# Retaining an odd number of row groups: one more group kept in SBUF and turned on the tensor engine, with a mixed pair in the second product

A Trainium2 kernel in raw Bass, reviewed for correctness before it was run.

## The reference

~~~python
import numpy as np
import jax
import jax.numpy as jnp
def _softmax(x, axis=-1):
    return jax.nn.softmax(x, axis=axis)
def _gelu(x):
    return jax.nn.gelu(x, approximate=True)
def _silu(x):
    return jax.nn.silu(x)
def _sigmoid(x):
    return jax.nn.sigmoid(x)
def _layernorm(x, axis=-1, eps=1e-05):
    m = jnp.mean(x, axis=axis, keepdims=True)
    v = jnp.var(x, axis=axis, keepdims=True)
    return (x - m) / jnp.sqrt(v + eps)
def _scatter_add(tgt, idx, src, axis=0):
    return tgt.at[idx].add(src)
def _segment_sum(src, seg, n):
    return jax.ops.segment_sum(src, seg, n)
kernel_name = 'mk_adj_preln_d1_adj_r2_b00a43'
def setup_inputs(seed: int=0):
    np.random.seed(seed)
    _w = jnp.asarray
    def _rec_inputs():
        import jax
        import jax.numpy as jnp
        _gk = jax.random.key(seed)
        x = 0.0001732 + 1 * jax.random.normal(jax.random.fold_in(_gk, 1), (5120, 64), jnp.float32)
        _a = jax.random.bernoulli(jax.random.fold_in(_gk, 2), 0.00078125, (5120, 5120))
        _af = _a.astype(jnp.float32)
        _af = _af * jax.random.uniform(jax.random.fold_in(_gk, 3), (5120, 5120), jnp.float32, 0.05, 0.02)
        adj = _af
        return (x, adj)
    x, adj = _rec_inputs()
    def _L0_gnn_setup():
        import jax, jax.numpy as jnp
        import numpy as np
        N_USERS = 2048
        N_ITEMS = 3072
        EMB = 64
        LN_EPS = 1e-05
        key = jax.random.key(seed)
        ks = jax.random.split(key, 10)
        N = N_USERS + N_ITEMS
        ego = jax.random.normal(ks[0], (N, EMB), jnp.float32)
        adj = (jax.random.uniform(ks[1], (N, N), jnp.float32) < 0.01).astype(jnp.float32) * 0.02
        xav = float(np.sqrt(6.0 / (EMB + EMB)))
        W_u = jax.random.uniform(ks[2], (EMB, EMB), jnp.float32, -xav, xav)
        W_i = jax.random.uniform(ks[3], (EMB, EMB), jnp.float32, -xav, xav)
        diag_u = jax.random.uniform(ks[4], (N_USERS,), jnp.float32, 0.99, 1.01)
        diag_i = jax.random.uniform(ks[5], (N_ITEMS,), jnp.float32, 0.99, 1.01)
        par_u = jax.random.uniform(ks[6], (2,), jnp.float32, 0.0, 0.99)
        par_i = jax.random.uniform(ks[7], (2,), jnp.float32, 0.0, 0.99)
        ln_gamma = jnp.ones((EMB,), jnp.float32)
        ln_beta = jnp.zeros((EMB,), jnp.float32)
        return {'ego_embeddings': ego, 'adj': adj, 'W_u': W_u, 'diag_u': diag_u, 'par_u': par_u, 'W_i': W_i, 'diag_i': diag_i, 'par_i': par_i, 'ln_gamma': ln_gamma, 'ln_beta': ln_beta}
    _L0_gnn_all = _L0_gnn_setup()
    _L0_gnn_in = {k: v for k, v in _L0_gnn_all.items() if k in ('W_u', 'diag_u', 'par_u', 'W_i', 'diag_i', 'par_i', 'ln_gamma', 'ln_beta')}
    del _L0_gnn_all
    return {'x': x, 'adj': adj, 'L0_gnn_W_u': _L0_gnn_in['W_u'], 'L0_gnn_diag_u': _L0_gnn_in['diag_u'], 'L0_gnn_par_u': _L0_gnn_in['par_u'], 'L0_gnn_W_i': _L0_gnn_in['W_i'], 'L0_gnn_diag_i': _L0_gnn_in['diag_i'], 'L0_gnn_par_i': _L0_gnn_in['par_i'], 'L0_gnn_ln_gamma': _L0_gnn_in['ln_gamma'], 'L0_gnn_ln_beta': _L0_gnn_in['ln_beta']}
def reference(x, adj, L0_gnn_W_u, L0_gnn_diag_u, L0_gnn_par_u, L0_gnn_W_i, L0_gnn_diag_i, L0_gnn_par_i, L0_gnn_ln_gamma, L0_gnn_ln_beta):
    import jax
    import jax.numpy as jnp
    def _L0_gnn_ref(ego_embeddings, adj, W_u, diag_u, par_u, W_i, diag_i, par_i, ln_gamma, ln_beta):
        import jax, jax.numpy as jnp
        import numpy as np
        N_USERS = 2048
        N_ITEMS = 3072
        EMB = 64
        LN_EPS = 1e-05
        nu = diag_u.shape[0]
        res = ego_embeddings
        ego_u = ego_embeddings[:nu]
        ego_i = ego_embeddings[nu:]
        u = par_u[0] * par_u[1] * (diag_u[:, None] * ego_u @ W_u) + ego_u
        i = par_i[0] * par_i[1] * (diag_i[:, None] * ego_i @ W_i) + ego_i
        e = jnp.concatenate([u, i], axis=0)
        h = adj @ (adj.T @ e)
        mu = jnp.mean(h, axis=-1, keepdims=True)
        var = jnp.var(h, axis=-1, keepdims=True)
        out = (h - mu) * jax.lax.rsqrt(var + LN_EPS) * ln_gamma + ln_beta + res
        return out
    h = jnp.maximum(_layernorm(x, axis=-1), 0.0)
    x = x + _L0_gnn_ref(h, adj, L0_gnn_W_u, L0_gnn_diag_u, L0_gnn_par_u, L0_gnn_W_i, L0_gnn_diag_i, L0_gnn_par_i, L0_gnn_ln_gamma, L0_gnn_ln_beta)
    return x
_drawn_inputs = setup_inputs
def setup_inputs(seed=0):
    import zlib
    import numpy as np
    out = dict(_drawn_inputs(seed))
    spreads = {'L0_gnn_ln_gamma': (1.0, 0.2), 'L0_gnn_ln_beta': (0.0, 0.1)}
    factors = {'L0_gnn_diag_u': 8.0, 'L0_gnn_W_i': 2.767, 'L0_gnn_diag_i': 8.0}
    for name, (base, spread) in spreads.items():
        noise = np.random.default_rng([zlib.crc32(name.encode()), seed]).standard_normal(out[name].shape)
        drawn = base * np.exp(spread * noise) if base else spread * noise
        out[name] = jnp.asarray(drawn.astype(out[name].dtype))
    for name, factor in factors.items():
        out[name] = (out[name] * factor).astype(out[name].dtype)
    return out
~~~

## The kernel before

This version passed the check below.

~~~python
import concourse.bass as bass
from concourse import mybir
from contextlib import ExitStack
def gnn_layer_kernel(nc, x, adj, W_u, diag_u, par_u, W_i, diag_i, par_i, gamma, beta, out):
    fp32 = mybir.dt.float32
    ALU = mybir.AluOpType
    ACT = mybir.ActivationFunctionType
    AX = mybir.AxisListType
    P = 128
    Q = 32
    NQ = P // Q
    N, D = x.shape
    BANK = 512
    ROWS = BANK
    GROUPS = N // ROWS
    PAIRS = GROUPS // 2
    RB = ROWS // P
    WIDTH = 2 * BANK
    PANELS = N // WIDTH
    BLOCKS = WIDTH // P
    SEG = WIDTH // NQ
    RETAINED = 4
    RPAIRS = RETAINED // 2
    SPAIRS = PAIRS - RPAIRS
    RING = 6
    HELD_BACK = RETAINED - 1
    HELD_TILES = BLOCKS // 2
    EARLY = 4
    FIRST_LAG = 4
    USER_GROUPS = diag_u.shape[0] // ROWS
    USER_PAIRS = USER_GROUPS // 2
    USER_BLOCKS = USER_GROUPS * RB
    ALL_BLOCKS = GROUPS * RB
    UB = 2 * RB
    EPS = 1e-5
    ctx = ExitStack()
    with ctx:
        def sb(name, shape, dt=fp32):
            return ctx.enter_context(nc.sbuf_tensor(name, shape, dt))
        def pb(name, shape, dt=fp32):
            return ctx.enter_context(nc.psum_tensor(name, shape, dt))
        def sem(name):
            return ctx.enter_context(nc.semaphore(name))
        panel = sb("panel", [P, GROUPS, RB * WIDTH])
        x_sb = sb("x_sb", [P, ALL_BLOCKS, D])
        e_sb = sb("e_sb", [P, ALL_BLOCKS, D])
        at_ring = sb("at_ring", [P, RING, 2, ROWS])
        tT_sb = sb("tT_sb", [D, WIDTH])
        t_blocks = sb("t_blocks", [P, BLOCKS, D])
        t_strided = sb("t_strided", [P, BLOCKS, D])
        ident = sb("ident", [P, P])
        w_blk = sb("w_blk", [P, 2, P])
        c_blk = sb("c_blk", [P, P])
        cg_blk = sb("cg_blk", [P, P])
        diag_sb = sb("diag_sb", [P, ALL_BLOCKS])
        par_sb = sb("par_sb", [P, 2, 2])
        par_product = sb("par_product", [P, 2, 1])
        gamma_sb = sb("gamma_sb", [P, D])
        beta_sb = sb("beta_sb", [P, D])
        eps_sb = sb("eps_sb", [P, 1])
        root_warm = sb("root_warm", [P, 1])
        stats = sb("stats", [P, 2 * PAIRS, 5, UB])
        h_ps = [pb(f"h_ps{k}", [P, BANK]) for k in range(PAIRS)]
        tT_ps = pb("tT_ps", [P, BANK])
        tr_ps = [pb(f"tr_ps{k}", [P, BANK]) for k in range(2)]
        x_in = [sem(f"x_in{u}") for u in range(PAIRS)]
        diag_in = sem("diag_in")
        affine_in = sem("affine_in")
        w_in = sem("w_in")
        w_zeroed = sem("w_zeroed")
        eps_ready = sem("eps_ready")
        ident_ready = sem("ident_ready")
        c_ready = sem("c_ready")
        centred = sem("centred")
        squared = sem("squared")
        summed = sem("summed")
        rooted = sem("rooted")
        normed = sem("normed")
        root_warmed = sem("root_warmed")
        ego_ready = sem("ego_ready")
        ego_turned = sem("ego_turned")
        egoT_ready = sem("egoT_ready")
        y_ready = sem("y_ready")
        res_summed = sem("res_summed")
        res_ready = sem("res_ready")
        e_ready = sem("e_ready")
        h_zeroed = sem("h_zeroed")
        natural_in = [sem(f"natural_in{g}") for g in range(GROUPS)]
        second_in = [sem(f"second_in{g}") for g in range(GROUPS)]
        t_summed = sem("t_summed")
        tr_filled = sem("tr_filled")
        tr_emptied = sem("tr_emptied")
        tT_ready = sem("tT_ready")
        t_turned = sem("t_turned")
        t_ready = sem("t_ready")
        at_filled = sem("at_filled")
        at_used = sem("at_used")
        h_summed = sem("h_summed")
        hT_ready = sem("hT_ready")
        h_turned = sem("h_turned")
        out_ready = sem("out_ready")
        last_out_ready = sem("last_out_ready")
        out_normed = sem("out_normed")
        out_scaled = sem("out_scaled")
        stored = sem("stored")
        vstep = sem("vstep")
        pstep = sem("pstep")
        def slot_natural(g):
            return panel[:, g, :].rearrange("p (r c) -> p r c", r=RB)
        def slot_columns(g, b):
            return slot_natural(g)[:, :, b * P:(b + 1) * P]
        def slots_second(k, b, halves):
            pair = panel[:, 2 * k + halves.start:2 * k + halves.stop, :].rearrange("p g (m c b) -> p (g m) c b", c=Q, b=BLOCKS)
            return pair[:, :, :, b]
        def work(g, k):
            return panel[:, g, k * BANK:(k + 1) * BANK]
        def rows64(ap):
            return ap.rearrange("p (n d) -> p n d", d=D)
        def by_group(bank):
            return bank[:, :].rearrange("p (r h d) -> p h r d", h=2, d=D)
        def per_row(ap):
            return ap.rearrange("p (n o) -> p n o", o=1).to_broadcast([P, UB, D])
        def per_column(ap):
            return ap.rearrange("p (o d) -> p o d", o=1).to_broadcast([P, UB, D])
        def unit(t, u):
            return t[:, u * UB:(u + 1) * UB, :]
        def load_natural(eng, g, p):
            src = adj[g * ROWS:(g + 1) * ROWS, bass.ds(p * WIDTH, WIDTH)]
            eng.dma_start(slot_natural(g), src.rearrange("(p r) c -> p r c", p=P)).then_inc(natural_in[g], 16)
        def load_second(eng, g, p, quadrants):
            for q in quadrants:
                src = adj[g * ROWS:(g + 1) * ROWS, bass.ds(p * WIDTH + q * SEG, SEG)]
                dst = panel[q * Q:(q + 1) * Q, g, :].rearrange("p (m c) -> p m c", c=SEG)
                eng.dma_start(dst, src.rearrange("(m p) c -> p m c", p=Q)).then_inc(second_in[g], 16)
        EGO_SLOT = GROUPS - 1
        OUT_SLOT = 0
        block = ctx.enter_context(nc.Block())
        @block.sync
        def _(sp):
            def load_x(u):
                src = x[u * 2 * ROWS:(u + 1) * 2 * ROWS, :].rearrange("(g p r) d -> p g (r d)", p=P, r=RB)
                dst = unit(x_sb, u).rearrange("p (g r) d -> p g (r d)", r=RB)
                sp.dma_start(dst, src).then_inc(x_in[u], 16)
            load_x(0)
            load_natural(sp, 0, 0)
            sp.wait_ge(w_zeroed, 1)
            for s, W in enumerate((W_u, W_i)):
                for half in range(2):
                    sp.dma_start(w_blk[half * D:(half + 1) * D, s, half * D:(half + 1) * D], W[:, :]).then_inc(w_in, 16)
            for u in range(1, PAIRS):
                load_x(u)
            for g in range(1, GROUPS):
                if g == EGO_SLOT:
                    sp.wait_ge(e_ready, PAIRS)
                load_natural(sp, g, 0)
            def second_half_of_queue(p):
                for g in range(RETAINED, GROUPS):
                    sp.wait_ge(t_summed, p * GROUPS + (g + 1))
                    load_second(sp, g, p, range(0, NQ // 2))
            with sp.Fori(0, PANELS - 1) as p:
                second_half_of_queue(p)
                for g in range(GROUPS):
                    if g < RETAINED:
                        sp.wait_ge(h_summed, p * RPAIRS + (g // 2 + 1))
                    else:
                        sp.wait_ge(at_filled, p * (SPAIRS * BLOCKS) + (g // 2 - RPAIRS + 1) * BLOCKS)
                    load_natural(sp, g, p + 1)
            second_half_of_queue(PANELS - 1)
            for k in range(PAIRS):
                if k < PAIRS - 1:
                    sp.wait_ge(out_ready, k + 1)
                for half in range(2):
                    if k == PAIRS - 1:
                        sp.wait_ge(last_out_ready, half + 1)
                    g = 2 * k + half
                    dst = out[g * ROWS:(g + 1) * ROWS, :].rearrange("(p r) d -> p (r d)", p=P)
                    src = x_sb[:, g * RB:(g + 1) * RB, :].rearrange("p r d -> p (r d)")
                    sp.dma_start(dst, src).then_inc(stored, 16)
            sp.wait_ge(stored, 16 * 2 * PAIRS)
        @block.gpsimd
        def _(pool):
            pool.memset(w_blk[:, :, :], 0.0).then_inc(w_zeroed, 1)
            pool.memset(ident[:, :], 0.0).then_inc(pstep, 1)
            pool.wait_ge(pstep, 1)
            pool.affine_select(out=ident[:, :], in_=ident[:, :], compare_op=ALU.not_equal, fill=1.0,
                               base=0, pattern=[[-1, P]], channel_multiplier=1).then_inc(ident_ready, 1)
            for u in range(PAIRS):
                pool.wait_ge(ego_ready, u + 1)
                pool.tensor_tensor(unit(x_sb, u), unit(x_sb, u), unit(e_sb, u), ALU.add).then_inc(res_summed, 1)
            pool.wait_ge(affine_in, 16 * 2)
            for u in range(PAIRS):
                pool.wait_ge(res_summed, u + 1)
                pool.tensor_tensor(unit(x_sb, u), unit(x_sb, u), per_column(beta_sb[:, :]),
                                   ALU.add).then_inc(res_ready, 1)
            pool.memset(c_blk[:, :], 0.0).then_inc(pstep, 1)
            pool.wait_ge(pstep, 2)
            for half in range(2):
                pool.memset(c_blk[half * D:(half + 1) * D, half * D:(half + 1) * D], -1.0 / D).then_inc(pstep, 1)
            pool.wait_ge(pstep, 4)
            pool.wait_ge(ident_ready, 1)
            pool.tensor_tensor(c_blk[:, :], c_blk[:, :], ident[:, :], ALU.add).then_inc(pstep, 1)
            pool.wait_ge(pstep, 5)
            pool.tensor_tensor(cg_blk[:, :].rearrange("p (h d) -> p h d", h=2),
                               c_blk[:, :].rearrange("p (h d) -> p h d", h=2),
                               gamma_sb[:, :].rearrange("p (o d) -> p o d", o=1).to_broadcast([P, 2, D]),
                               ALU.mult).then_inc(c_ready, 1)
            for k in range(PAIRS - 1):
                c = rows64(work(OUT_SLOT, k % 2))
                pool.wait_ge(out_normed, 2 * k + 2)
                pool.tensor_tensor(c, c, per_column(gamma_sb[:, :]), ALU.mult).then_inc(out_scaled, 1)
                pool.wait_ge(out_scaled, k + 1)
                pool.tensor_tensor(unit(x_sb, k), unit(x_sb, k), c, ALU.add).then_inc(out_ready, 1)
        @block.scalar
        def _(act):
            for n, par in enumerate((par_u, par_i)):
                act.dma_start(par_sb[:, n, :], par.rearrange("(o n) -> o n", o=1).to_broadcast([P, 2])).then_inc(diag_in, 16)
            for blocks, diag in ((slice(0, USER_BLOCKS), diag_u), (slice(USER_BLOCKS, ALL_BLOCKS), diag_i)):
                act.dma_start(diag_sb[:, blocks].rearrange("p (g r) -> p g r", r=RB),
                              diag.rearrange("(g p r) -> p g r", p=P, r=RB)).then_inc(diag_in, 16)
            act.wait_ge(eps_ready, 1)
            nc.scalar.activation(root_warm[:, :], eps_sb[:, :], ACT.Sqrt).then_inc(root_warmed, 1)
            def squares(n):
                act.wait_ge(centred, n + 1)
                slot = EGO_SLOT if n < PAIRS else OUT_SLOT
                nc.scalar.activation(work(slot, 2 + n % 2), work(slot, n % 2), ACT.Square).then_inc(squared, 1)
            def root(n):
                act.wait_ge(summed, n + 1)
                nc.scalar.activation(stats[:, n, 3, :], stats[:, n, 2, :], ACT.Sqrt,
                                     bias=eps_sb[:, 0:1], scale=1.0 / D).then_inc(rooted, 1)
            def egoT_copy(u):
                act.wait_ge(ego_turned, u + 1)
                if u >= 2:
                    act.wait_ge(y_ready, u - 1)
                nc.scalar.activation(work(EGO_SLOT, 4 + u % 2), h_ps[u][:, :], ACT.Copy).then_inc(egoT_ready, 1)
            for u in range(PAIRS):
                squares(u)
                if u >= 2:
                    egoT_copy(u - 1)
                root(u)
                act.wait_ge(normed, u + 1)
                nc.scalar.activation(unit(e_sb, u), rows64(work(EGO_SLOT, u % 2)), ACT.Relu).then_inc(ego_ready, 1)
                if u == 0:
                    egoT_copy(0)
            egoT_copy(PAIRS - 1)
            for t, v in ((gamma_sb, gamma), (beta_sb, beta)):
                act.dma_start(t[:, :], v.rearrange("(o n) -> o n", o=1).to_broadcast([P, D])).then_inc(affine_in, 16)
            def slot_back(p, g, blocks=range(BLOCKS)):
                for b in blocks:
                    n = g * BLOCKS + b
                    act.wait_ge(tr_filled, p * (RETAINED * BLOCKS) + (n + 1))
                    src = tr_ps[n % 2][:, :].rearrange("c (r s p) -> c s p r", r=RB, s=RB)
                    dst = slot_columns(g, b).rearrange("c s (p r) -> c s p r", r=RB)
                    nc.scalar.activation(dst, src, ACT.Copy).then_inc(tr_emptied, 1)
            def load_second_half(p, g):
                act.wait_ge(t_summed, p * GROUPS + (g + 1))
                load_second(act, g, p, range(NQ // 2, NQ))
            with act.Fori(0, PANELS) as p:
                for g in range(HELD_BACK):
                    slot_back(p, g)
                slot_back(p, HELD_BACK, range(HELD_TILES))
                for g in range(RETAINED, GROUPS - 1):
                    load_second_half(p, g)
                act.wait_ge(t_summed, p * GROUPS + GROUPS)
                nc.scalar.activation(tT_sb[:, BANK:WIDTH], tT_ps[D:P, :], ACT.Copy).then_inc(tT_ready, 1)
                slot_back(p, HELD_BACK, range(HELD_TILES, BLOCKS))
                load_second_half(p, GROUPS - 1)
            def squares_h(k):
                n = PAIRS + k
                act.wait_ge(h_turned, k + 1)
                for half in range(2):
                    for r in range(RB):
                        j = half * RB + r
                        last = nc.scalar.activation(work(OUT_SLOT, 2)[:, j * D:(j + 1) * D],
                                                    by_group(tr_ps[k % 2])[:, half, r, :], ACT.Square,
                                                    accum_out=stats[:, n, 2, j:j + 1])
                last.then_inc(squared, 1)
                act.wait_ge(squared, n + 1)
                nc.scalar.activation(stats[:, n, 3, :], stats[:, n, 2, :], ACT.Sqrt,
                                     bias=eps_sb[:, 0:1], scale=1.0 / D).then_inc(rooted, 1)
            def hT_copy(k):
                if k < RPAIRS:
                    act.wait_ge(h_summed, (PANELS - 1) * RPAIRS + k + 1)
                else:
                    act.wait_ge(at_used, (PANELS - 1) * (SPAIRS * BLOCKS) + (k - RPAIRS + 1) * BLOCKS)
                if k >= 2:
                    act.wait_ge(h_turned, k - 1)
                nc.scalar.activation(work(OUT_SLOT, 4 + k % 2), h_ps[k][:, :], ACT.Copy).then_inc(hT_ready, 1)
            for k in range(PAIRS + 1):
                if k < PAIRS:
                    hT_copy(k)
                if 1 <= k < PAIRS:
                    squares_h(k - 1)
            n = 2 * PAIRS - 1
            act.wait_ge(h_turned, PAIRS)
            nc.scalar.activation(work(OUT_SLOT, 3).rearrange("p (h r d) -> p h r d", h=2, d=D),
                                 by_group(tr_ps[(PAIRS - 1) % 2]), ACT.Square).then_inc(squared, 1)
            act.wait_ge(summed, PAIRS + 1)
            nc.scalar.activation(stats[:, n, 3, :], stats[:, n, 2, :], ACT.Sqrt,
                                 bias=eps_sb[:, 0:1], scale=1.0 / D).then_inc(rooted, 1)
        @block.vector
        def _(dve):
            chain = [0]
            def link(ins):
                chain[0] += 1
                ins.then_inc(vstep, 1)
                dve.wait_ge(vstep, chain[0])
            nc.vector.memset(eps_sb[:, :], EPS).then_inc(eps_ready, 1)
            def centre(n, src, dst):
                link(nc.vector.reduce_sum(stats[:, n, 0, :], src, axis=AX.X))
                link(nc.vector.tensor_scalar(stats[:, n, 1, :], stats[:, n, 0, :], -1.0 / D, None, ALU.mult))
                nc.vector.tensor_tensor(dst, src, per_row(stats[:, n, 1, :]), ALU.add).then_inc(centred, 1)
            def square_sum(n, slot):
                dve.wait_ge(squared, n + 1)
                nc.vector.reduce_sum(stats[:, n, 2, :], rows64(work(slot, 2 + n % 2)), axis=AX.X).then_inc(summed, 1)
            def norm(n, slot):
                dve.wait_ge(rooted, n + 1)
                link(nc.vector.reciprocal(stats[:, n, 4, :], stats[:, n, 3, :]))
                c = rows64(work(slot, n % 2))
                return nc.vector.tensor_tensor(c, c, per_row(stats[:, n, 4, :]), ALU.mult)
            def e_rows(u):
                dve.wait_ge(y_ready, u + 1)
                y = rows64(h_ps[u][:, :])
                scaled = rows64(work(EGO_SLOT, 6))
                if u:
                    dve.wait_ge(e_ready, u)
                link(nc.vector.tensor_tensor(scaled, y, per_row(diag_sb[:, u * UB:(u + 1) * UB]), ALU.mult))
                dve.wait_ge(res_summed, u + 1)
                nc.vector.tensor_tensor(unit(e_sb, u), unit(e_sb, u), scaled, ALU.add).then_inc(e_ready, 1)
                nc.vector.memset(h_ps[u][:, :], 0.0).then_inc(h_zeroed, 1)
            for u in range(PAIRS + 1):
                if u < PAIRS:
                    dve.wait_ge(x_in[u], 16)
                    if u >= 2:
                        dve.wait_ge(ego_ready, u - 1)
                    centre(u, unit(x_sb, u), rows64(work(EGO_SLOT, u % 2)))
                    square_sum(u, EGO_SLOT)
                    norm(u, EGO_SLOT).then_inc(normed, 1)
                if u == 0:
                    dve.wait_ge(diag_in, 16 * 4)
                    link(nc.vector.tensor_tensor(par_product[:, :, :], par_sb[:, :, 0:1], par_sb[:, :, 1:2], ALU.mult))
                    for n, blocks in enumerate((slice(0, USER_BLOCKS), slice(USER_BLOCKS, ALL_BLOCKS))):
                        link(nc.vector.tensor_scalar(diag_sb[:, blocks], diag_sb[:, blocks], par_product[:, n, :],
                                                     None, ALU.mult))
                    e_rows(0)
                if u >= 2:
                    e_rows(u - 1)
            def take_tT(p):
                dve.wait_ge(t_summed, p * GROUPS + GROUPS)
                nc.vector.tensor_copy(tT_sb[:, 0:BANK], tT_ps[0:D, :]).then_inc(tT_ready, 1)
                take_t(p, 0, t_blocks)
            def take_t(p, n, t):
                dve.wait_ge(t_turned, 2 * p + (n + 1))
                nc.vector.tensor_copy(t[:, :, :], rows64(tT_ps[:, :])).then_inc(t_ready, 1)
            def wait_second(p, g):
                dve.wait_ge(second_in[g], p * (16 * NQ) + 16 * NQ)
            def turn_second(p, k, b, halves=slice(0, 2)):
                n = (k - RPAIRS) * BLOCKS + b
                if n >= RING:
                    dve.wait_ge(at_used, p * (SPAIRS * BLOCKS) + (n + 1 - RING))
                turned = nc.vector.transpose(at_ring[:, n % RING, halves, :].rearrange("p g (m c) -> p (g m) c", c=Q),
                                             slots_second(k, b, halves))
                if halves.stop == 2:
                    turned.then_inc(at_filled, 1)
            with dve.Fori(0, PANELS - 1) as p:
                take_tT(p)
                for k in range(RPAIRS, PAIRS):
                    wait_second(p, 2 * k)
                    wait_second(p, 2 * k + 1)
                    for b in range(BLOCKS):
                        if (k, b) == (RPAIRS, EARLY):
                            take_t(p, 1, t_strided)
                        turn_second(p, k, b)
            def scaled_rows(n, bank, half, dst):
                rstd = stats[:, n, 4, half * RB:(half + 1) * RB].rearrange("p (r o) -> p r o", o=1)
                return nc.vector.tensor_tensor(dst.rearrange("p (h r) d -> p h r d", h=2)[:, half, :, :],
                                               by_group(bank)[:, half, :, :], rstd.to_broadcast([P, RB, D]), ALU.mult)
            def norm_h(k):
                n = PAIRS + k
                dve.wait_ge(rooted, n + 1)
                link(nc.vector.reciprocal(stats[:, n, 4, :], stats[:, n, 3, :]))
                if k >= 2:
                    dve.wait_ge(out_ready, k - 1)
                for half in range(2):
                    scaled_rows(n, tr_ps[k % 2], half, rows64(work(OUT_SLOT, k % 2))).then_inc(out_normed, 1)
            last = PANELS - 1
            take_tT(last)
            for k in range(RPAIRS, PAIRS - 1):
                wait_second(last, 2 * k)
                wait_second(last, 2 * k + 1)
                if k == RPAIRS + 1:
                    norm_h(0)
                for b in range(BLOCKS):
                    if (k, b) == (RPAIRS, EARLY):
                        take_t(last, 1, t_strided)
                    turn_second(last, k, b)
            norm_h(1)
            for half in range(2):
                wait_second(last, 2 * k + 2 + half)
                for b in range(RING // 2):
                    turn_second(last, PAIRS - 1, b, slice(half, half + 1))
            for b in range(RING // 2, BLOCKS):
                turn_second(last, PAIRS - 1, b)
            for k in range(2, PAIRS - 1):
                norm_h(k)
            n = 2 * PAIRS - 1
            dve.wait_ge(squared, n + 1)
            nc.vector.reduce_sum(stats[:, n, 2, :], rows64(work(OUT_SLOT, 3)), axis=AX.X).then_inc(summed, 1)
            dve.wait_ge(rooted, n + 1)
            link(nc.vector.reciprocal(stats[:, n, 4, :], stats[:, n, 3, :]))
            dve.wait_ge(h_turned, PAIRS + 1)
            dve.wait_ge(res_ready, PAIRS)
            for half in range(2):
                g = GROUPS - 2 + half
                link(scaled_rows(n, tT_ps, half, rows64(work(OUT_SLOT, 6))))
                nc.vector.tensor_tensor(x_sb[:, g * RB:(g + 1) * RB, :], x_sb[:, g * RB:(g + 1) * RB, :],
                                        rows64(work(OUT_SLOT, 6))[:, half * RB:(half + 1) * RB, :],
                                        ALU.add).then_inc(last_out_ready, 1)
        @block.tensor
        def _(pe):
            def turn_ego(u):
                pe.wait_ge(ego_ready, u + 1)
                for j in range(RB):
                    last = nc.tensor.transpose(h_ps[u][:, j * P:(j + 1) * P],
                                               e_sb[:, u * UB + 2 * j:u * UB + 2 * j + 2, :], ident[:, :])
                last.then_inc(ego_turned, 1)
            def times_W(u):
                pe.wait_ge(egoT_ready, u + 1)
                for j in range(RB):
                    last = nc.tensor.matmul(h_ps[u][:, j * P:(j + 1) * P],
                                            work(EGO_SLOT, 4 + u % 2)[:, j * P:(j + 1) * P],
                                            w_blk[:, 0 if u < USER_PAIRS else 1, :], start=True, stop=True)
                last.then_inc(y_ready, 1)
            def turn_tiles(p, g, blocks):
                for b in blocks:
                    n = g * BLOCKS + b
                    if n >= 2:
                        pe.wait_ge(tr_emptied, p * (RETAINED * BLOCKS) + (n - 1))
                    for rb in range(RB):
                        last = nc.tensor.transpose(tr_ps[n % 2][:, rb * P:(rb + 1) * P],
                                                   slot_columns(g, b)[:, rb, :], ident[:, :])
                    last.then_inc(tr_filled, 1)
            def tiles_beside(g):
                if 1 <= g <= HELD_BACK:
                    return g - 1, range(BLOCKS)
                if g == RETAINED:
                    return HELD_BACK, range(HELD_TILES)
                return None, ()
            def sum_t(p, g, turned, blocks):
                pe.wait_ge(natural_in[g], p * 16 + 16)
                for rb in range(RB):
                    for half in range(2):
                        last = nc.tensor.matmul(tT_ps[half * D:(half + 1) * D, :], e_sb[:, g * RB + rb, :],
                                                slot_natural(g)[:, rb, half * BANK:(half + 1) * BANK],
                                                start=(g == 0 and rb == 0),
                                                stop=(g == GROUPS - 1 and rb == RB - 1))
                    if rb == RB - 1:
                        last.then_inc(t_summed, 1)
                    turn_tiles(p, turned, blocks[len(blocks) * rb // RB:len(blocks) * (rb + 1) // RB])
            def turn_t(columns):
                for b in range(BLOCKS):
                    last = nc.tensor.transpose(tT_ps[:, b * D:(b + 1) * D], columns(b), ident[0:D, 0:D])
                last.then_inc(t_turned, 1)
            def finish_t(p):
                turn_tiles(p, HELD_BACK, range(HELD_TILES, HELD_TILES + 1))
                pe.wait_ge(tT_ready, 2 * p + 2)
                turn_tiles(p, HELD_BACK, range(HELD_TILES + 1, HELD_TILES + 2))
                turn_t(lambda b: tT_sb[:, b * P:(b + 1) * P])
                turn_tiles(p, HELD_BACK, range(HELD_TILES + 2, BLOCKS))
            def rows_of_h(k):
                pe.wait_ge(hT_ready, k + 1)
                if k >= 2:
                    pe.wait_ge(out_normed, 2 * (k - 1))
                if k == 0:
                    pe.wait_ge(c_ready, 1)
                rows = work(OUT_SLOT, 4 + k % 2).rearrange("d (p r) -> d r p", r=RB)
                for matrix, bank in ((c_blk, tr_ps[k % 2]), (cg_blk, tT_ps))[:1 if k < PAIRS - 1 else 2]:
                    for rb in range(RB):
                        last = nc.tensor.matmul(bank[:, rb * P:(rb + 1) * P], rows[:, rb, :], matrix[:, :],
                                                start=True, stop=True)
                    last.then_inc(h_turned, 1)
            def sum_h(p, k, between=None):
                if k == 0:
                    pe.wait_ge(t_ready, 2 * p + 1)
                if k == RPAIRS:
                    pe.wait_ge(t_ready, 2 * p + 2)
                if k < RPAIRS:
                    pe.wait_ge(tr_emptied, p * (RETAINED * BLOCKS) + (2 * k + 2) * BLOCKS)
                for b in range(BLOCKS):
                    if b == BLOCKS // 2 and between is not None:
                        rows_of_h(between)
                    n = (k - RPAIRS) * BLOCKS + b
                    if k >= RPAIRS:
                        pe.wait_ge(at_filled, p * (SPAIRS * BLOCKS) + (n + 1))
                    for half in range(2):
                        if k < RPAIRS:
                            t, tile = t_blocks, slot_columns(2 * k + half, b)
                        else:
                            t, tile = t_strided, at_ring[:, n % RING, half, :]
                        last = nc.tensor.matmul(h_ps[k][half * D:(half + 1) * D, :], t[:, b, :], tile,
                                                start=False, stop=True, skip_group_check=True)
                    if k >= RPAIRS:
                        last.then_inc(at_used, 1)
                if k < RPAIRS:
                    last.then_inc(h_summed, 1)
                if k == 0:
                    turn_t(lambda b: tT_sb[:, :].rearrange("d (c b) -> d c b", b=BLOCKS)[:, :, b])
            pe.wait_ge(ident_ready, 1)
            turn_ego(0)
            pe.wait_ge(w_in, 16 * 4)
            times_W(0)
            for g in range(GROUPS):
                if 1 <= g < PAIRS:
                    turn_ego(g)
                if 2 <= g <= PAIRS:
                    times_W(g - 1)
                if g % 2 == 0:
                    pe.wait_ge(e_ready, g // 2 + 1)
                sum_t(0, g, *tiles_beside(g - FIRST_LAG))
            finish_t(0)
            pe.wait_ge(h_zeroed, PAIRS)
            with pe.Fori(0, PANELS - 1) as p:
                for k in range(PAIRS):
                    sum_h(p, k)
                for g in range(GROUPS):
                    sum_t(p + 1, g, *tiles_beside(g))
                finish_t(p + 1)
            for k in range(PAIRS):
                sum_h(PANELS - 1, k, k - 1 if k else None)
            rows_of_h(PAIRS - 1)
_INS = ['x', 'adj', 'L0_gnn_W_u', 'L0_gnn_diag_u', 'L0_gnn_par_u', 'L0_gnn_W_i', 'L0_gnn_diag_i',
        'L0_gnn_par_i', 'L0_gnn_ln_gamma', 'L0_gnn_ln_beta']
_OUTS = [((5120, 64), 'float32')]
def kernel(**inputs):
    import numpy as _np
    import concourse.bacc as _bacc
    from concourse import mybir as _mybir
    from concourse.bass_utils import run_bass_kernel_spmd as _run
    nc = _bacc.Bacc("TRN2", target_bir_lowering=False, num_devices=1,
                    dynamic_dma_scratch_size=1024)
    arrays, args = {}, []
    for name in _INS:
        a = _np.ascontiguousarray(inputs[name])
        arrays[f"in_{name}_dram"] = a
        args.append(nc.dram_tensor(f"in_{name}_dram", a.shape, _mybir.dt.from_np(a.dtype), kind="ExternalInput").ap())
    for i, (shape, dtype) in enumerate(_OUTS):
        dt = _mybir.dt.from_np(_np.dtype(dtype))
        args.append(nc.dram_tensor(f"out_{i}_dram", shape, dt, kind="ExternalOutput").ap())
    gnn_layer_kernel(nc, *args)
    r = _run(nc, [arrays], core_ids=[0])
    return r.results[0]["out_0_dram"]
~~~

## The change

The kernel reads each adjacency panel once for `adj.T @ e`. For the second product it either turns the tiles already in SBUF on the tensor engine (retained groups) or reloads them and turns them with 32x32 vector transposes (streamed groups). The change raises the retained groups from four to five, so group 4 is no longer loaded twice per panel. Pair 2 becomes mixed: its first half takes `t_blocks` and the turned slot, its second half takes `t_strided` and the ring. The first panel starts turning tiles one group earlier so that the extra group fits before the panel ends.

~~~diff
--- before.py
+++ after.py
@@ -18,16 +18,16 @@
     WIDTH = 2 * BANK
     PANELS = N // WIDTH
     BLOCKS = WIDTH // P
     SEG = WIDTH // NQ
-    RETAINED = 4
+    RETAINED = 5
     RPAIRS = RETAINED // 2
     SPAIRS = PAIRS - RPAIRS
     RING = 6
     HELD_BACK = RETAINED - 1
     HELD_TILES = BLOCKS // 2
     EARLY = 4
-    FIRST_LAG = 4
+    FIRST_LAG = 3
     USER_GROUPS = diag_u.shape[0] // ROWS
     USER_PAIRS = USER_GROUPS // 2
     USER_BLOCKS = USER_GROUPS * RB
     ALL_BLOCKS = GROUPS * RB
@@ -159,10 +159,12 @@
                     load_second(sp, g, p, range(0, NQ // 2))
             with sp.Fori(0, PANELS - 1) as p:
                 second_half_of_queue(p)
                 for g in range(GROUPS):
-                    if g < RETAINED:
+                    if g < 2 * RPAIRS:
                         sp.wait_ge(h_summed, p * RPAIRS + (g // 2 + 1))
+                    elif g < RETAINED:
+                        sp.wait_ge(at_used, p * (SPAIRS * BLOCKS) + BLOCKS)
                     else:
                         sp.wait_ge(at_filled, p * (SPAIRS * BLOCKS) + (g // 2 - RPAIRS + 1) * BLOCKS)
                     load_natural(sp, g, p + 1)
             second_half_of_queue(PANELS - 1)
@@ -352,9 +354,14 @@
                 dve.wait_ge(t_turned, 2 * p + (n + 1))
                 nc.vector.tensor_copy(t[:, :, :], rows64(tT_ps[:, :])).then_inc(t_ready, 1)
             def wait_second(p, g):
                 dve.wait_ge(second_in[g], p * (16 * NQ) + 16 * NQ)
-            def turn_second(p, k, b, halves=slice(0, 2)):
+            def second_halves(k):
+                return slice(max(RETAINED - 2 * k, 0), 2)
+            def wait_pair(p, k):
+                for half in range(second_halves(k).start, 2):
+                    wait_second(p, 2 * k + half)
+            def turn_second(p, k, b, halves):
                 n = (k - RPAIRS) * BLOCKS + b
                 if n >= RING:
                     dve.wait_ge(at_used, p * (SPAIRS * BLOCKS) + (n + 1 - RING))
                 turned = nc.vector.transpose(at_ring[:, n % RING, halves, :].rearrange("p g (m c) -> p (g m) c", c=Q),
@@ -363,14 +370,13 @@
                     turned.then_inc(at_filled, 1)
             with dve.Fori(0, PANELS - 1) as p:
                 take_tT(p)
                 for k in range(RPAIRS, PAIRS):
-                    wait_second(p, 2 * k)
-                    wait_second(p, 2 * k + 1)
+                    wait_pair(p, k)
                     for b in range(BLOCKS):
                         if (k, b) == (RPAIRS, EARLY):
                             take_t(p, 1, t_strided)
-                        turn_second(p, k, b)
+                        turn_second(p, k, b, second_halves(k))
             def scaled_rows(n, bank, half, dst):
                 rstd = stats[:, n, 4, half * RB:(half + 1) * RB].rearrange("p (r o) -> p r o", o=1)
                 return nc.vector.tensor_tensor(dst.rearrange("p (h r) d -> p h r d", h=2)[:, half, :, :],
                                                by_group(bank)[:, half, :, :], rstd.to_broadcast([P, RB, D]), ALU.mult)
@@ -384,23 +390,22 @@
                     scaled_rows(n, tr_ps[k % 2], half, rows64(work(OUT_SLOT, k % 2))).then_inc(out_normed, 1)
             last = PANELS - 1
             take_tT(last)
             for k in range(RPAIRS, PAIRS - 1):
-                wait_second(last, 2 * k)
-                wait_second(last, 2 * k + 1)
+                wait_pair(last, k)
                 if k == RPAIRS + 1:
                     norm_h(0)
                 for b in range(BLOCKS):
                     if (k, b) == (RPAIRS, EARLY):
                         take_t(last, 1, t_strided)
-                    turn_second(last, k, b)
+                    turn_second(last, k, b, second_halves(k))
             norm_h(1)
             for half in range(2):
                 wait_second(last, 2 * k + 2 + half)
                 for b in range(RING // 2):
                     turn_second(last, PAIRS - 1, b, slice(half, half + 1))
             for b in range(RING // 2, BLOCKS):
-                turn_second(last, PAIRS - 1, b)
+                turn_second(last, PAIRS - 1, b, slice(0, 2))
             for k in range(2, PAIRS - 1):
                 norm_h(k)
             n = 2 * PAIRS - 1
             dve.wait_ge(squared, n + 1)
@@ -482,18 +487,18 @@
                 if k == 0:
                     pe.wait_ge(t_ready, 2 * p + 1)
                 if k == RPAIRS:
                     pe.wait_ge(t_ready, 2 * p + 2)
-                if k < RPAIRS:
-                    pe.wait_ge(tr_emptied, p * (RETAINED * BLOCKS) + (2 * k + 2) * BLOCKS)
+                if 2 * k < RETAINED:
+                    pe.wait_ge(tr_emptied, p * (RETAINED * BLOCKS) + min(2 * k + 2, RETAINED) * BLOCKS)
                 for b in range(BLOCKS):
                     if b == BLOCKS // 2 and between is not None:
                         rows_of_h(between)
                     n = (k - RPAIRS) * BLOCKS + b
                     if k >= RPAIRS:
                         pe.wait_ge(at_filled, p * (SPAIRS * BLOCKS) + (n + 1))
                     for half in range(2):
-                        if k < RPAIRS:
+                        if 2 * k + half < RETAINED:
                             t, tile = t_blocks, slot_columns(2 * k + half, b)
                         else:
                             t, tile = t_strided, at_ring[:, n % RING, half, :]
                         last = nc.tensor.matmul(h_ps[k][half * D:(half + 1) * D, :], t[:, b, :], tile,
~~~

## The check

The check is the build for the chip, then a run in the instruction-level simulator with its race detector on. The run must end, and the outputs must be finite and agree with the reference within bounds. The ways it can end:

A. it passes
B. a data race: two accesses to the same memory (SBUF, PSUM or DRAM) that nothing orders, a PSUM bank conflict among them
C. a semaphore race: a wait that different increments can meet, or an increment or clear that is not ordered with a wait and can change what the wait sees
D. deadlock or hang: instructions wait on each other for ever, whether the build finds the cycle, the simulator stops, or the run times out
E. NaN or inf turns up in an output or on the way
F. wrong values: finite, but they differ from the reference by more than the check allows
G. a read of memory that was never written or still holds another tile's data, or an access out of bounds
H. the build refuses the kernel: no space, an operand or instruction that the hardware rules do not allow, or a check of the builder such as low-precision accumulation
I. the chip stops the program with an error

## The review, before the run

With the new constants, GROUPS=10, PAIRS=5, RETAINED=5, RPAIRS=2, SPAIRS=3, HELD_BACK=4 and BLOCKS=8.

**Slot 4, now retained.**
- PE reads it in `sum_t(p,4)`. It turns the slot beside group 5 (beside group 8 in panel 0) and in `finish_t`. ACT writes it back after `tr_filled`.
- `sum_h` at k=2 waits for `tr_emptied` ≥ 40p + min(6,5)·8 = 40p+40, which covers all eight written-back blocks.
- The next natural load waits for `at_used` ≥ 24p+8. That is the last half-1 matmul of pair 2, and the half-0 reads of slot 4 come earlier in PE order.
- No second load touches slot 4, because both queues start at RETAINED=5.

**Slot 5.** `second_halves(2)` is `slice(1,2)`, so DVE waits only for `second_in[5]` and reads `panel[:, 5:6]`. The natural reload waits for `at_filled` ≥ 24p+8, the eight pair-2 transposes. `halves.stop == 2` holds, so each still increments. Groups 6–7 and 8–9 wait for 16 and 24.

**Ring.** Half 0 of the ring is unwritten for pair 2. PE takes `slot_columns` there because 2·2+0 < 5. Pairs 3 and 4 write both halves. The `at_used` throttle still counts 24 per panel. Reuse across panels is ordered through `take_tT`'s wait on `t_summed`.

**t_blocks, read one pair longer.** It is rewritten after `t_turned` ≥ 2p+3, from `finish_t(p+1)`. That follows `sum_h(p,2)` on PE.

**tr_filled and tr_emptied.** Both sides count 40 per panel, n = 0..39. In `finish_t`, tile 36 needs 35 emptied, tile 37 needs 36, and tiles 38 and 39 need 37 and 38. ACT empties 32..35 before its second-half loads, and 36..39 after its `tT_sb` copy. PE reaches tile 38 only after `tT_ready`, so nothing waits in a circle. Tiles 0 and 1 of the next panel carry no wait, but the k=2 wait for 40 came before them.

**Least trusted place: `tr_ps[0]` in the last panel.** `rows_of_h(0)` runs inside `sum_h(last,1)`, where PE has waited only for 40p+32, while tile 38 of group 4 also uses `tr_ps[0]`. Before, the k=1 wait covered every tile.
- The remaining order is `pe.wait_ge(hT_ready, k + 1)`. `hT_copy(0)` follows the whole ACT loop, and therefore `slot_back(last,4,…)`, in ACT's FIFO order.
- The passing version already relies on ACT completing in order. In `squares_h` one increment on the last of eight activations covers them all. So this is ordered.
- `rows_of_h(1)` comes after the k=2 wait for 40.

**Prologue with FIRST_LAG=3.** Tile turning now starts at g=4, and from tile 2 on PE needs ACT inside its loop.
- ACT's last prologue step, `egoT_copy(4)`, needs `ego_turned` ≥ 5 and `y_ready` ≥ 3.
- `turn_ego(4)` is issued at g=4 before `sum_t(0,4)`, and `times_W(2)` at g=3.
- DVE's `norm(4)` comes after `e_rows(2)`, which needs the same `y_ready` ≥ 3. `times_W(4)` at g=5 is not needed by ACT. No cycle.
- g−3 = 5 gives g=8 for group 4's first half, so every tile is turned exactly once.

**Tail.** `hT_copy(2)` waits for `at_used` ≥ 96+8, which covers both halves of mixed bank `h_ps[2]`. The `norm_h(0)` placement at k=3 and the final split pair are unchanged. After the loop, k is 3, so the waits are on groups 8 and 9.

**Layout.** `slot_back` restores row order s·128+4p+r, and the ring gives 32m+p, so both give natural rows. `t_blocks` pairs with column 128b+partition, and `t_strided` with 8·partition+b. The halves write disjoint quadrants.

**Build.** A one-half transpose AP already occurred in the last pair. No buffer or bank is added. Loop expressions with factors such as 24 and 10 already built.

Numerics: the products are the same and stay fp32.

Chances: A 91%, B 4%, C 1%, D 2%, E 0.3%, F 1%, G 0.4%, H 0.2%, I 0.1%.

Forecast: A.

## The result

The version passed the check.

## An earlier try

An earlier version of this change deadlocked:

~~~text
DeadlockException: Deadlock detected!
simulate(): machine quiescent with 7 timeline(s) still parked — deadlock:
  core 0 I-2071: parked on DeviceAcquire { device: Engine { engine: Pool, component: WAIT_STAGE }, role: OTHER, parts: DeviceParts { mask: 65535, mode: 0 } }
  core 0 I-2076: parked on SemWait { wait: SyncWait { sync_type: semaphore, id: 97, ant_name: Some("barrier_Pool_Activation_PE_DVE_SP_release"), wait_mode: sem_ge_imm, wait_value: Some(1), wait_reg: None }, receive_overhead_ns: 4 }
  core 0 I-2078: parked on SemWait { wait: SyncWait { sync_type: semaphore, id: 97, ant_name: Some("barrier_Pool_Activation_PE_DVE_SP_release"), wait_mode: sem_ge_imm, wait_value: Some(1), wait_reg: None }, receive_overhead_ns: 12 }
  core 0 I-2080: parked on SemWait { wait: SyncWait { sync_type: semaphore, id: 97, ant_name: Some("barrier_Pool_Activation_PE_DVE_SP_release"), wait_mode: sem_ge_imm, wait_value: Some(1), wait_reg: None }, receive_overhead_ns: 11 }
  core 0 I-234: parked on SemWait { wait: SyncWait { sync_type: semaphore, id: 157, ant_name: Some("out_ready"), wait_mode: sem_ge_imm, wait_value: Some(4), wait_reg: None }, receive_overhead_ns: 0 }
[cut]
~~~

From that version to this one:

~~~diff
--- before.py
+++ after.py
@@ -19,7 +19,7 @@
     PANELS = N // WIDTH
     BLOCKS = WIDTH // P
     SEG = WIDTH // NQ
-    RETAINED = 6
+    RETAINED = 5
     RPAIRS = RETAINED // 2
     SPAIRS = PAIRS - RPAIRS
     RING = 6
@@ -160,8 +160,10 @@
             with sp.Fori(0, PANELS - 1) as p:
                 second_half_of_queue(p)
                 for g in range(GROUPS):
-                    if g < RETAINED:
+                    if g < 2 * RPAIRS:
                         sp.wait_ge(h_summed, p * RPAIRS + (g // 2 + 1))
+                    elif g < RETAINED:
+                        sp.wait_ge(at_used, p * (SPAIRS * BLOCKS) + BLOCKS)
                     else:
                         sp.wait_ge(at_filled, p * (SPAIRS * BLOCKS) + (g // 2 - RPAIRS + 1) * BLOCKS)
                     load_natural(sp, g, p + 1)
@@ -353,7 +355,12 @@
                 nc.vector.tensor_copy(t[:, :, :], rows64(tT_ps[:, :])).then_inc(t_ready, 1)
             def wait_second(p, g):
                 dve.wait_ge(second_in[g], p * (16 * NQ) + 16 * NQ)
-            def turn_second(p, k, b, halves=slice(0, 2)):
+            def second_halves(k):
+                return slice(max(RETAINED - 2 * k, 0), 2)
+            def wait_pair(p, k):
+                for half in range(second_halves(k).start, 2):
+                    wait_second(p, 2 * k + half)
+            def turn_second(p, k, b, halves):
                 n = (k - RPAIRS) * BLOCKS + b
                 if n >= RING:
                     dve.wait_ge(at_used, p * (SPAIRS * BLOCKS) + (n + 1 - RING))
@@ -364,12 +371,11 @@
             with dve.Fori(0, PANELS - 1) as p:
                 take_tT(p)
                 for k in range(RPAIRS, PAIRS):
-                    wait_second(p, 2 * k)
-                    wait_second(p, 2 * k + 1)
+                    wait_pair(p, k)
                     for b in range(BLOCKS):
                         if (k, b) == (RPAIRS, EARLY):
                             take_t(p, 1, t_strided)
-                        turn_second(p, k, b)
+                        turn_second(p, k, b, second_halves(k))
             def scaled_rows(n, bank, half, dst):
                 rstd = stats[:, n, 4, half * RB:(half + 1) * RB].rearrange("p (r o) -> p r o", o=1)
                 return nc.vector.tensor_tensor(dst.rearrange("p (h r) d -> p h r d", h=2)[:, half, :, :],
@@ -385,21 +391,20 @@
             last = PANELS - 1
             take_tT(last)
             for k in range(RPAIRS, PAIRS - 1):
-                wait_second(last, 2 * k)
-                wait_second(last, 2 * k + 1)
+                wait_pair(last, k)
                 if k == RPAIRS + 1:
                     norm_h(0)
                 for b in range(BLOCKS):
                     if (k, b) == (RPAIRS, EARLY):
                         take_t(last, 1, t_strided)
-                    turn_second(last, k, b)
+                    turn_second(last, k, b, second_halves(k))
             norm_h(1)
             for half in range(2):
                 wait_second(last, 2 * k + 2 + half)
                 for b in range(RING // 2):
                     turn_second(last, PAIRS - 1, b, slice(half, half + 1))
             for b in range(RING // 2, BLOCKS):
-                turn_second(last, PAIRS - 1, b)
+                turn_second(last, PAIRS - 1, b, slice(0, 2))
             for k in range(2, PAIRS - 1):
                 norm_h(k)
             n = 2 * PAIRS - 1
@@ -483,8 +488,8 @@
                     pe.wait_ge(t_ready, 2 * p + 1)
                 if k == RPAIRS:
                     pe.wait_ge(t_ready, 2 * p + 2)
-                if k < RPAIRS:
-                    pe.wait_ge(tr_emptied, p * (RETAINED * BLOCKS) + (2 * k + 2) * BLOCKS)
+                if 2 * k < RETAINED:
+                    pe.wait_ge(tr_emptied, p * (RETAINED * BLOCKS) + min(2 * k + 2, RETAINED) * BLOCKS)
                 for b in range(BLOCKS):
                     if b == BLOCKS // 2 and between is not None:
                         rows_of_h(between)
@@ -492,7 +497,7 @@
                     if k >= RPAIRS:
                         pe.wait_ge(at_filled, p * (SPAIRS * BLOCKS) + (n + 1))
                     for half in range(2):
-                        if k < RPAIRS:
+                        if 2 * k + half < RETAINED:
                             t, tile = t_blocks, slot_columns(2 * k + half, b)
                         else:
                             t, tile = t_strided, at_ring[:, n % RING, half, :]
~~~

## Which parts matter

Each of these was run through the same check:

- the change without its part at lines 486 to 495 (from `if k < RPAIRS:`) of the kernel before: read memory that it had not written, or went out of bounds ("RuntimeError: Attempt to read data for sbuf tensor at_ring (id: 9) accessed memory that's uninitialized")

## Why

With five retained groups, RPAIRS is 2 and SPAIRS is 3. Pair 2 is therefore mixed: group 4 is retained and group 5 is streamed. The operand choice, the waits on second loads, the ring writes and the reload of slot 4 could no longer be decided by the pair alone.

**Operands of the mixed pair.** PE chooses by `if 2 * k + half < RETAINED:`. At k=2, half 0 gives 4 < 5, so it takes `t_blocks` and `slot_columns(4, b)`. Half 1 takes `t_strided` and the ring. DVE agrees: `second_halves(2)` is `slice(1, 2)`, so it writes only half 1 of the ring for this pair.

The run without lines 486 to 495 bears this out. PE then read ring half 0, and the tool stopped with "Attempt to read data for sbuf tensor at_ring (id: 9) accessed memory that's uninitialized".

**Turned tiles.** PE waits for `p * (RETAINED * BLOCKS) + min(2 * k + 2, RETAINED) * BLOCKS`, which is 40p+40 at k=2. ACT makes 40 `tr_emptied` increments per panel. The left-out part also held this wait, but that run failed on the ring read, so the wait was not tested alone.

By the code, the wait is needed. ACT writes back the last four tiles of group 4 after issuing the second loads of groups 5 to 8. PE's own waits in `finish_t` reach 40p+38, so they cover tiles 36 and 37 but not 38 and 39, and `at_filled` for pair 2 does not depend on the write-back of those two. Without the wait, PE in the looped panels could read blocks 6 and 7 of slot 4 too early (not run). The same wait protects the next panel's tiles 0 and 1, which have no wait of their own.

**Reloading slot 4.** SP waits for `at_used` at 24p+8, which the half-1 matmul of the pair's last block raises after the half-0 read of slot 4. Two slips were close at hand, neither run.
- The old branch would wait for `h_summed` at 2p+3. PE raises that only in `sum_h(p + 1, 0)`, after `sum_t(p + 1, 4)`, which needs this very load. That would be a cycle.
- The `at_filled` branch would fire before PE's last read of slot 4, which would be a race.

**Waits on second loads.** Nothing raises `second_in[4]`. `wait_pair` starts at half 1, so DVE waits only for group 5. The old pair of waits would have stopped DVE (not run).

**The earlier try.** With RETAINED at 6, RPAIRS was 3. In the last panel, DVE's loop `for k in range(RPAIRS, PAIRS - 1):` ran only k=3, so `if k == RPAIRS + 1:` was never true and `norm_h(0)` was never issued.

DVE issued `norm_h(1)`, then `norm_h(2)` and `norm_h(3)`, which makes six `out_normed` increments. In its k=3 trip Pool waits for 2·3+2 = 8 before it can raise `out_ready` to 4. SP, in its store loop, waits for `out_ready` ≥ 4. The message shows a wait for `out_ready` ≥ 4, which the code has only in SP's store loop, and an instruction held at Pool's wait stage. Pool's own semaphore is not named in the lines shown, so that link comes from the count.

With RPAIRS at 2 the loop runs k=2 and 3, `norm_h(0)` is issued at k=3, and `out_normed` reaches 8.

**`tr_ps[0]` in the last panel.** `rows_of_h(0)` writes this bank inside `sum_h(last, 1)`, where the waits in `sum_h` have reached 32 of the panel's 40 tiles and those in `finish_t` 38, so no count covers tile 38. Its order after tile 38's read is `pe.wait_ge(hT_ready, k + 1)`. `hT_copy(0)` follows ACT's whole loop, so its completion implies the earlier reads only if ACT completes in order. The race detector raised nothing there.

**FIRST_LAG.** At 3, group 4's first tiles are turned beside group 8. At 4 they would be turned beside group 9, which still exists, so by count this constant is not needed for correctness (not run).

## On a chip

No chip run is shown. The order on `tr_ps[0]` in the last panel rests on ScalarE finishing its instructions in order: the Trainium skill's PSUM page calls that queue strict FIFO, which by itself does not say when each read is complete, and says that two engines meeting in one bank and quadrant raise an error on hardware.

## The review in hindsight

The forecast of A was right. The deciding steps were the counts for the mixed pair: half 0 goes to `slot_columns` "because 2·2+0 < 5", and the k=2 wait of 40p+40 covers every written-back tile. The run without those lines confirms the first of these.

The doubt over `tr_ps[0]` was well placed. Its figure of 40p+32 leaves out the waits in `finish_t`, which reach 40p+38, but tile 38 is uncovered by either count. The review closed it with the `hT_ready` wait and ACT's order, and noted that `squares_h` already relied on that order.

One line was thin. The tail was cleared as "The `norm_h(0)` placement at k=3 and the final split pair are unchanged". That is true, but it holds only because RPAIRS stays 2 and `range(RPAIRS, PAIRS - 1)` still contains RPAIRS + 1. No count of `norm_h` calls against Pool's waits on `out_normed` was written out. That is the very spot where the earlier try, with RPAIRS at 3, deadlocked.

## What to carry to other kernels

When a constant that sets loop bounds changes, list every `if` inside those loops that compares the index with an expression of it, and check that the range still reaches that value. In the earlier try a call guarded this way vanished, and the semaphore it fed stayed two short.

When a unit that was all one kind becomes mixed, check for each half that the operand the reader picks is the one some writer filled. Here the run with the old choice read ring bytes that nothing had written.
